# A change to a kernel

A Trainium2 kernel in raw Bass. Each change is traced through the code before it is run; then its result is given, and at the end why.

## The inputs

The reference program's inputs, by name, type and shape:

~~~text
L0_attn_a_x: float32 [4, 1024, 128]
L0_attn_a_Wqkv: float32 [384, 128]
L0_attn_a_bqkv: float32 [384]
L0_attn_a_Wo: float32 [128, 128]
L0_attn_a_bo: float32 [128]
L0_attn_b_W_in: float32 [2, 512, 128]
L0_attn_b_conv_w: float32 [2, 256, 4]
L0_attn_b_conv_b: float32 [2, 256]
L0_attn_b_W_x: float32 [2, 40, 256]
L0_attn_b_W_dt: float32 [2, 256, 8]
L0_attn_b_b_dt: float32 [2, 256]
L0_attn_b_A_log: float32 [2, 256, 16]
L0_attn_b_D: float32 [2, 256]
L0_attn_b_W_out: float32 [2, 128, 256]
L0_ffn_gate_weight: float32 [8, 128]
L0_ffn_shared_gate_up: float32 [1876, 128]
L0_ffn_shared_down: float32 [128, 938]
L0_ffn_experts_gate_up: float32 [8, 1876, 128]
L0_ffn_experts_down: float32 [8, 128, 938]
~~~

## The kernel

This version passes the check below. Parts that the changes do not touch are left out, as marked.

~~~python
from contextlib import ExitStack
import concourse.bass as bass
from concourse import mybir
import numpy as np
F32 = mybir.dt.float32
BF16 = mybir.dt.bfloat16
I32 = mybir.dt.int32
U32 = mybir.dt.uint32
ALU = mybir.AluOpType
ACT = mybir.ActivationFunctionType
AX = mybir.AxisListType
ds = bass.ds
P = 128
B, T, D = 4, 1024, 128
NT = B * T // P
TPB = T // P
EPS = 1e-5
H, HD = 16, 8
HG = 32 // HD
NG = H // HG
NW = P // 32
# ... lines 22 to 36 stand in the diff
QUARTERS = 4
IN_FLIGHT = 8
LATE = 2
COMBINED = 6
COMBINE_AFTER = 4
ROW = D + 1
NL, DI, NS, TAPS, RANK = 2, 256, 16, 4, 8
HALF = DI // P
STREAMS = 2
XR = 2 * NS + RANK
SEG = 512
def wait(eng, sem, value):
    if isinstance(value, int) and value <= 0:
        return
    eng.wait_ge(sem, value)
def hybrid_block_kernel(nc, a, out):
    ctx = ExitStack()
    with ctx:
        def sb(name, shape, dt=F32, scope=ctx):
            return scope.enter_context(nc.sbuf_tensor(name, shape, dt))
        def sem(name, scope=ctx):
# ... lines 58 to 64 stand in the diff
        row_stats = sb("row_stats", [P, NT, 6])
        apart = sb("apart", [P, NT])
        ones_tile = sb("ones_tile", [P, NT])
        all_ones = sb("all_ones", [P, P])
        before = sb("before", [P, P])
        ahead = sb("ahead", [P, E])
        tile_number = sb("tile_number", [P, SLOTS])
        tile_start = sb("tile_start", [P, SLOTS])
        token_row = sb("token_row", [P, 2 * NT], I32)
        nobody = sb("nobody", [P, ROW], I32)
        routed = [nc.dram_tensor(f"routed_{n}", (SLOTS * P, ROW), F32, kind="Internal").ap() for n in range(2)]
        expert_out = [nc.dram_tensor(f"expert_out_{n}", (2 * B * T + P, D), F32, kind="Internal").ap() for n in range(2)]
        x_in = sem("x_in")
        small_in = sem("small_in")
        experts_in = sem("experts_in")
        prefilled = sem("prefilled")
        def load_x(sp):
            x_d = a["x"].rearrange("(t p) d -> p t d", p=P)
            x_s = X[:].rearrange("p (t d) -> p t d", d=D)
# ... lines 84 to 94 stand in the diff
                sp.dma_start(dst[:], a[name]).then_inc(experts_in, 16)
            for n in range(E, -1, -1):
                load_expert(sp, n, experts_in)
        lodgers_in = sem("lodgers_in")
        row_summed = sem("row_summed")
        s_out = sem("s_out")
        summed = [0]
# ... lines 102 to 108 stand in the diff
            sp.wait_ge(s_nobody, 16)
            for dst in routed:
                sp.dma_start(dst.rearrange("(t p) r -> p t r", p=P), nobody[:].bitcast(F32).unsqueeze(1).to_broadcast([P, SLOTS, ROW])).then_inc(prefilled, 16)
        def row_sums(dve, t):
            dve.bn_stats(row_stats[:, ds(t, 1), :], X[:, ds(t * D, D)]).then_inc(row_summed, 1)
        def whole(x):
            return x
        def variances(dve, s_stats, s_var, of=whole, nth=1):
# ... lines 117 to 125 left out
            dve.scalar_tensor_tensor(gap, gap, 0.25, gap, ALU.mult, ALU.mult).then_inc(s_stats, 1)
            dve.wait_ge(s_stats, nth * 2)
            dve.tensor_tensor(var, var, gap, ALU.add).then_inc(s_var, 1)
        def inverses(dve, s_std, s_rstd, nth=1, of=whole):
            dve.wait_ge(s_std, nth)
            dve.reciprocal(of(rstd[:]), of(rstd[:])).then_inc(s_rstd, 1)
            dve.wait_ge(s_rstd, nth)
        def deviations(act, s_var, s_std, nth=1, of=whole):
            act.wait_ge(s_var, nth)
            act.activation(of(rstd[:]), of(rstd[:]), ACT.Sqrt).then_inc(s_std, 1)
        def layernorm(dve, dst, t):
            return dve.tensor_scalar(dst, X[:, ds(t * D, D)], mean[:, ds(t, 1)], rstd[:, ds(t, 1)], ALU.subtract, ALU.mult)
        def attention():
            scope = ExitStack()
            with scope:
                def tb(name, shape, dt=F32):
                    return sb(name, shape, dt, scope)
                def ts(name):
                    spent.append(sem("at_" + name, scope))
                    return spent[-1]
# ... lines 146 to 165 left out
                own = tb("own", [P, 2, 2, P])
                ysum = tb("ysum", [P, P])
                yT = tb("yT", [P, P])
                score_ps = scope.enter_context(nc.psum_tensor("score_ps", [P, NG, SEG], F32))
                turn_ps = scope.enter_context(nc.psum_tensor("turn_ps", [P, NG, P], F32))
                pv_ps = scope.enter_context(nc.psum_tensor("pv_ps", [P, 2, SEG], F32))
                qkv_ps = scope.enter_context(nc.psum_tensor("qkv_ps", [P, SEG], F32))
# ... lines 173 to 204 left out
                with nc.Block() as block:
                    @block.sync
                    def _(sp):
# ... lines 208 to 213 left out
                    def _(pool):
                        pool.wait_ge(small_in, SMALL)
                        def body(n, r):
# ... lines 217 to 236 left out
                    def _(act):
# ... lines 238 to 242 left out
                        def body(n, r):
# ... lines 244 to 288 left out
                    def _(dve):
# ... lines 290 to 298 left out
                        def body(n, r):
# ... lines 300 to 357 left out
                    def _(pe):
                        pe.wait_ge(small_in, SMALL)
                        spread_count, mask_count, turned_count = (pe.alloc_register(x) for x in ("spread_count", "mask_count", "turned_count"))
                        def products(r, half):
                            for g in range(half * NG // 2, (half + 1) * NG // 2):
                                for w in range(NW):
                                    for odd in range(2):
                                        mm = pe.matmul(pv_ps[32 * g:32 * g + 32, odd, 0:2 * P].rearrange("p (j c) -> p j c", j=2)[:, :, 32 * w:32 * w + 32],
# ... lines 366 to 369 left out
                        def v_of(r, windows, at):
                            for w in windows:
                                for odd in range(2):
                                    mm = pe.matmul(qkv_ps[64 * odd:64 * odd + 64, (at + w % 2) * P:(at + w % 2 + 1) * P], xnT[:, r % B, 32 * w:32 * w + KW],
                                                   wqkvT[:, 2 * D:3 * D], start=True, stop=True)
                            return mm
                        def body(n, r):
                            if alive(n, r + 1):
# ... lines 378 to 385 left out
                                for w in range(NW):
                                    for g in range(NG):
                                        mm = pe.matmul(score_ps[32 * w:32 * w + 32, g, 0:HG * KW], qT[32 * g:32 * g + 32, s, 32 * w:32 * w + 32],
# ... lines 389 to 396 left out
                            if alive(n, r - 1):
# ... lines 398 to 401 left out
                                for g in range(NG):
                                    mm = pe.transpose(turn_ps[:, g, :], probs[:, s, 2 * g:2 * g + 2, :].rearrange("p h k -> p (h k)"), ident[:])
                                mm.then_inc(s_turn, 1)
                            if alive(n, r + 2):
# ... lines 406 to 410 left out
                                mm = v_of(r + 2, (0, 1), 2)
                                mm.then_inc(s_qkv, 1)
                            if alive(n, r - 1):
# ... lines 414 to 417 left out
                                for g in range(NG):
                                    mm = pe.transpose(turn_ps[:, g, :], probs[:, s, H // 2 + 2 * g:H // 2 + 2 * g + 2, :].rearrange("p h k -> p (h k)"), ident[:])
                                mm.then_inc(s_turn, 1)
# ... lines 421 to 424 left out
                            if alive(n, r - 1):
# ... lines 426 to 429 left out
                                pe.wait_ge(s_turned, 2 * t + 2 if isinstance(t, int) else turned_count)
# ... lines 431 to 439 left out
                        run(pe.Fori, body)
        def ffn(n):
            scope = ExitStack()
            with scope:
                def tb(name, shape, dt=F32):
                    return sb(f"f{n}_" + name, shape, dt, scope)
                def ts(name):
# ... lines 447 to 455 stand in the diff
                        return sb(f"f{n}_" + name, shape, dt, inner)
                    scratch = tb("scratch", [P, LATE * SEG])
                    probs, rest, chosen, taken = (scratch[:, k * NT * E:(k + 1) * NT * E].rearrange("p (t e) -> p t e", e=E) for k in range(4))
                    top = tb("top", [P, NT])
                    next_top = tb("next_top", [P, NT])
                    red = tb("red", [P, NT])
                    many = tb("many", [P, max(E * NT, SLOTS * E)])
# ... lines 463 to 474 left out
                    place_i = tb("place_i", [P, 2, NT], I32)
                    expert_f = tb("expert_f", [P, SLOTS])
                    weights_at = tb("weights_at", [P, SLOTS // UNROLL + 1, UNROLL], I32)
                    xin = tb("xin", [P, 2, ROW])
# ... lines 479 to 511 stand in the diff
                                chunk(g, c, follows)
                                if isinstance(g, int):
                                    after(g, c)
                        group(groups[0], False)
# ... lines 516 to 520 left out
                    EARLY_GROUPS, LATE_GROUPS = range(GROUPS - LATE), range(GROUPS - LATE, GROUPS)
                    def run(fori, body, before=lambda m: None):
                        def turn(m):
                            before(m)
                            for i in range(UNROLL):
                                body(m * UNROLL + i, i % 2, i)
# ... lines 527 to 530 left out
                    def exists(t):
                        return not isinstance(t, int) or 0 <= t < SLOTS
                    with nc.Block() as block:
                        @block.vector
                        def _(dve):
                            count = [0]
                            def own(ins):
                                count[0] += 1
                                ins.then_inc(s_r, 1)
                                dve.wait_ge(s_r, count[0])
                            def per_token(x):
                                return x.unsqueeze(2).to_broadcast([P, NT, E])
                            variances(dve, s_stats, s_var)
# ... lines 544 to 550 stand in the diff
                            logits = xt_ps[:, 0:NT * E].rearrange("p (t e) -> p t e", e=E)
                            def shift():
                                dve.wait_ge(s_logit, 1)
                                own(dve.tensor_reduce(red[:], logits, AX.X, ALU.max))
                                dve.tensor_tensor(probs, logits, per_token(red[:]), ALU.subtract).then_inc(s_shift, 1)
                            def choose(it, best, choice):
                                own(dve.tensor_reduce(best[:], it[:], AX.X, ALU.max))
                                own(dve.tensor_tensor(chosen, it[:], per_token(best[:]), ALU.is_equal))
# ... lines 559 to 578 left out
                            def count_tiles():
                                dve.wait_ge(s_count, 1)
                                own(dve.tensor_copy(sums[:], count_ps[:, 1]))
                                for e in range(E):
                                    ins = dve.tensor_tensor_scan(upto[:, :, e], ones_tile[:], sums[:, :, e], 0.0, ALU.mult, ALU.add)
# ... lines 584 to 600 left out
                            def find_experts():
# ... lines 602 to 607 left out
                                full = SLOTS // UNROLL
                                by_turn = expert_f[:, 0:full * UNROLL].rearrange("p (m i) -> p m i", i=UNROLL)
                                dve.tensor_copy(weights_at[:, 0:full, :], by_turn)
                                dve.tensor_copy(weights_at[:, full, 0:SLOTS % UNROLL], expert_f[:, full * UNROLL:SLOTS]).then_inc(s_route, 1)
                            router = [normalise, choose_first, choose_second, shares, lambda: None, count_tiles, find_places, find_experts]
                            def chunk(g, c, follows):
# ... lines 614 to 618 left out
                                dve.tensor_tensor(acts[c % 2][w], gates[w, c % 2, :], up_half, ALU.mult).then_inc(s_hS, 1)
                                if follows and c == 2:
                                    end(g - 1)
                            def end(g):
                                dve.wait_ge(s_tS, g + 1)
                                dve.tensor_tensor(X[:, ds(g * SEG, SEG)], X[:, ds(g * SEG, SEG)], ta_ps[:], ALU.add).then_inc(s_xS, 1)
                            def beside(g, c):
                                if g == 0:
                                    if c + 2 < GROUPS:
                                        normalise_rows(c + 2)
                                    elif c == NC - 1:
                                        shift()
# ... lines 631 to 647 stand in the diff
                                    dve.wait_ge(s_back, k + 1)
                                    dve.tensor_copy(back_to[:, 1 - s:2 - s], back[:, 1 - s:2 - s])
                                    dve.wait_ge(s_down, t)
                                    dve.tensor_copy(yout[:, 1 - s, :], y_ps[:, 0:D]).then_inc(s_y, 1)
                            run(dve.Fori, body)
                            SHARES = [(j, g, w) for c in range(QUARTERS) for g, w in ((G0, w0), (G1, w1)) for j in range(c * NT // QUARTERS, (c + 1) * NT // QUARTERS)]
                            def combine(first, stop):
                                final = []
                                for j, g, w in SHARES[first:stop]:
# ... lines 657 to 659 left out
                                    ins = dve.scalar_tensor_tensor(X[:, j * D:(j + 1) * D], g[:, j, :], w[:, j:j + 1], X[:, j * D:(j + 1) * D],
                                                                   ALU.mult, ALU.add)
                                ins.then_inc(s_sum, 1)
# ... lines 663 to 675 left out
                        def _(act):
                            deviations(act, s_var, s_std)
                            def copy_columns(g):
                                act.wait_ge(s_turn, g + 1)
                                act.activation(cols[:, g * SEG:(g + 1) * SEG], (ta_ps, tb_ps)[g % 2][:], ACT.Copy).then_inc(s_cols, 1)
# ... lines 681 to 687 left out
                            def chunk(g, c, follows):
# ... lines 689 to 691 left out
                                act.activation(gates[chunk_rows(c), c % 2, :], up_ps[0:P if c < NC - 1 else ITAIL, 2 * (c % 2), :], ACT.Silu).then_inc(s_gS, 1)
                                if follows and c == 0:
                                    copy_out(g - 1)
                            def copy_out(g):
                                act.wait_ge(s_dS, g * NC + NC)
                                wait(act, s_tS, g)
                                act.activation(out_cols[:], y_ps[:], ACT.Copy).then_inc(s_yS, 1)
                            shared(act.Fori, chunk, copy_out, EARLY_GROUPS, beside)
                            act.wait_ge(s_route, 1)
                            act.activation(late_cols[:], cols[:, LATE_GROUPS[0] * SEG:GROUPS * SEG], ACT.Copy).then_inc(s_late, 1)
                            def next_columns(t, s):
                                act.wait_ge(s_tx, t + 1)
                                act.activation(xT[:, s, :], xt_ps[:, 0:P], ACT.Copy).then_inc(s_xT2, 1)
                            def body(t, s, i):
# ... lines 706 to 724 stand in the diff
                        @block.tensor
                        def _(pe):
                            pe.wait_ge(experts_in, EXPERTS_IN)
                            def turn(g):
# ... lines 729 to 735 stand in the diff
                                for t in range(g * GROUP, (g + 1) * GROUP):
                                    mm = pe.matmul(xt_ps[:, t * E:(t + 1) * E], cols[:, t * P:(t + 1) * P], gateT[:], start=True, stop=True)
                                if g == GROUPS - 1:
                                    mm.then_inc(s_logit, 1)
                            def beside(g, c):
                                if g == 0:
                                    if c + 1 < GROUPS:
                                        turn(c + 1)
# ... lines 744 to 748 left out
                            def chunk(g, c, follows):
                                k = g * NC + c
                                tokens = late_cols[:, (g - LATE_GROUPS[0]) * SEG:(g - LATE_GROUPS[0] + 1) * SEG] if isinstance(g, int) and g in LATE_GROUPS else cols[:, ds(g * SEG, SEG)]
                                wait(pe, s_hS, k - 1)
                                if c < NC - 1:
# ... lines 754 to 760 stand in the diff
                                elif follows:
                                    down(g - 1, NC - 1)
                                if follows and c == 1:
                                    turn_out(g - 1)
                            def down(g, c):
# ... lines 766 to 768 left out
                                pe.wait_ge(s_hS, g * NC + (c + 1))
                                pe.matmul(y_ps[:], experts[w, DOWN_AT + c * D:DOWN_AT + (c + 1) * D], acts[c % 2][w], start=(c == 0), stop=(c == NC - 1), skip_group_check=True).then_inc(s_dS, 1)
                            def turn_out(g):
                                pe.wait_ge(s_yS, g + 1)
                                wait(pe, s_xS, g)
                                for i in range(GROUP):
                                    mm = pe.transpose(ta_ps[:, i * P:(i + 1) * P], out_cols[:, i * P:(i + 1) * P], ident[:])
                                mm.then_inc(s_tS, 1)
                            def end(g):
                                down(g, NC - 1)
                                turn_out(g)
                            turn(0)
                            pe.wait_ge(s_cols, 1)
# ... lines 782 to 791 stand in the diff
                                if not isinstance(m, int) or m > 0:
                                    where[-1] = nc.tensor.snap(tile_before, min_val=0, max_val=(E - 1) * EXPERT)
                                found_tiles = UNROLL if not isinstance(m, int) or m < SLOTS // UNROLL else SLOTS % UNROLL
                                _, found = nc.values_load_multi_w_load_instructions(weights_at[0:1, ds(m, 1), 0:found_tiles], engines=[mybir.EngineType.PE], min_val=0, max_val=(E - 1) * EXPERT)
                                where.update(enumerate(found))
                            def turn_in(t, s):
                                pe.wait_ge(s_xin[s], (t - s) * 8 + 16)
                                pe.transpose(xt_ps[:, 0:P], xin[:, s, 0:D], ident[:]).then_inc(s_tx, 1)
# ... lines 800 to 838 stand in the diff
                            pe.wait_ge(s_late, 1)
                            pe.wait_ge(s_y, SLOTS)
                            shared(pe.Fori, chunk, end, LATE_GROUPS)
                        @block.sync
                        def _(sp):
                            if n == 0:
                                for used in spent:
                                    sp.sem_clear(used)
# ... lines 847 to 849 left out
                            for k in range(IN_FLIGHT):
                                sp.wait_ge(s_sent[k], 2 * NT // IN_FLIGHT * 16)
                            def load(k, s):
                                wait(sp, s_back, k - 1)
                                wait(sp, s_tx, k - 1)
                                sp.dma_start(xin[:, s, :], routed[n][ds(k * P, P), :]).then_inc(s_xin[s], 16)
# ... lines 856 to 859 left out
                            for q in range(2):
                                sp.wait_ge(s_home[q], (SLOTS + 1 - q) // 2 * 16)
                            for c in range(QUARTERS):
                                for q, g in enumerate((G0, G1)):
                                    j = slice(c * NT // QUARTERS, (c + 1) * NT // QUARTERS)
                                    sp.dma_start(g[:, j, :],
                                                 expert_out[n][q * B * T:(q + 1) * B * T, :].rearrange("(t p) d -> p t d", p=P)[:, j, :]).then_inc(s_g[c], 16)
                            if n == 1:
                                for c in range(QUARTERS):
                                    j = slice(c * NT // QUARTERS, (c + 1) * NT // QUARTERS)
                                    sp.wait_ge(s_sum, -(-2 * j.stop // COMBINED))
                                    if c == QUARTERS - 1:
                                        sp.wait_ge(s_xS, GROUPS)
                                    sp.dma_start(out.rearrange("(t p) d -> p t d", p=P)[:, j, :], X[:].rearrange("p (t d) -> p t d", d=D)[:, j, :]).then_inc(s_out, 16)
                                sp.wait_ge(s_out, 16 * QUARTERS)
# ... lines 875 to 885 stand in the diff
                            pool.wait_ge(s_route, 1)
                            for k in range(2 * NT):
# ... lines 888 to 894 stand in the diff
                                pool.reg_add(result, result, 1)
                                if not isinstance(k, int):
                                    pool.reg_mov(stored, (k + s) * 8)
                                pool.wait_ge(s_route, 1)
                                pool.wait_ge(s_y, result)
# ... lines 900 to 909 stand in the diff
                def tb(name, shape, dt=F32):
                    return sb("m_" + name, shape, dt, scope)
                def ts(name):
                    return sem("m_" + name, scope)
                C = T // SEG
                HIST = TAPS - 1
                RING, DECAYS, B_RING, C_RING, SEEN = 4, 8, 4, 2, 4
# ... lines 917 to 941 left out
                xT = lodge(at, B * T)
                at += B * T
                hT = lodge(at, STREAMS * T).rearrange("p (s t) -> p s t", s=STREAMS)
# ... lines 945 to 962 left out
                ps = scope.enter_context(nc.psum_tensor("m_ps", [P, 8, SEG], F32))
                Y = ps[:, 0:2, :]
                PB = ps[:, 2:2 + B_RING, :]
                PC = ps[:, 2 + B_RING, :]
                SIDE = ps[:, 7, :]
# ... lines 968 to 975 left out
                s_drive, s_decay, s_c_sb, s_state, s_seen, s_y = ts("drive"), ts("decay"), ts("c_sb"), ts("state"), ts("seen"), ts("y")
                first_weights = [(in_wT[:], "m_inT"), (taps[:], "m_taps"), (conv_b[:], "m_conv_b"), (skip[:], "m_skip"), (decay[:], "m_A_log")]
                weights = [(gateT_w[:], "m_gateT"),
# ... lines 979 to 1001 left out
                def run(fori, prepare, step, beside=lambda j: None):
# ... lines 1003 to 1008 left out
                    with fori(0, B // STREAMS) as p:
                        with fori(0, C) as c:
                            turn = p * C + c
                            where = lambda bs, m: p * (STREAMS * TPB * m) + c * (SEG // P * m) + bs * TPB * m
# ... lines 1013 to 1020 left out
                with nc.Block() as block:
                    @block.sync
                    def _(sp):
# ... lines 1024 to 1028 left out
                    def _(pe):
                        pe.sem_inc(s_acc, SEEN)
                        pe.sem_inc(s_turn, 2)
                        def turn(j):
                            pe.wait_ge(s_xT, j + 1)
                            pe.wait_ge(s_ln, j + 1)
                            for i in range(SEG // P):
                                mm = pe.transpose(ps[:, 4 + j % 2, i * P:(i + 1) * P], xn[:, j % 2, i * P:(i + 1) * P], ident[:])
                            mm.then_inc(s_turn, 1)
# ... lines 1038 to 1049 left out
                        def prepare(n, l, s, unit, turn, c):
# ... lines 1051 to 1054 left out
                            if n == ROWS_AT:
                                pe.wait_ge(s_silu, unit + 1)
                                for h in range(HALF):
                                    mm = pe.matmul(SIDE[0:XR], x_w[:, l * HALF + h, :], u(s)[:, h, :], start=(h == 0), stop=(h == HALF - 1))
# ... lines 1059 to 1063 left out
                        def accumulate(g, n):
                            pe.wait_ge(s_seen, g + (RING + 1))
                            for h in range(HALF):
                                mm = pe.matmul(Y[:, h, :], ident[:], seen[:, n % SEEN, h, :], start=False, stop=(n == NS - 1), skip_group_check=True)
                            mm.then_inc(s_acc, 1)
                        def step(n, i, unit, turn, c, where):
# ... lines 1070 to 1095 left out
                            if n == HEAD - 1 and where:
# ... lines 1097 to 1099 left out
                                if bl < NL - 1:
                                    for h in range(HALF):
                                        mm = pe.matmul(SIDE, out_w[:, bl * HALF + h, :], z(bs)[:, h, :], start=(h == 0), stop=(h == HALF - 1))
# ... lines 1103 to 1109 left out
                    def _(act):
# ... lines 1111 to 1114 left out
                        def columns(j):
                            s, c, q = chunk_of(j)
                            at = (s * B + q) * SEG
                            act.wait_ge(s_turn, j + 3)
                            act.activation(xT[:, at:at + SEG], ps[:, 4 + j % 2, :], ACT.Copy).then_inc(s_xT, 1)
# ... lines 1120 to 1191 left out
                    def _(pool):
# ... lines 1193 to 1214 left out
                    def _(dve):
# ... lines 1216 to 1221 left out
                        def beside(j):
                            dve.wait_ge(s_turn, j + 1)
                            dve.wait_ge(s_added, j + 1)
                            for i in range(SEG // P):
                                ins = layernorm(dve, xn[:, j % 2, i * P:(i + 1) * P], j * (SEG // P) + i)
# ... lines 1227 to 1258 left out
                        def step(n, i, unit, turn, c, where):
# ... lines 1260 to 1270 left out
                            for h in range(HALF):
                                dve.wait_ge(s_state, g * 2 + (h + (DECAYS - 2) * HALF + 1))
                                dve.tensor_tensor(drive[:, n % 2, h, :], delta_u[:, s, h, :], PB[:, n % B_RING, :], ALU.mult).then_inc(s_drive, 1)
                            dve.wait_ge(s_seen, g + 1)
                            for h in range(HALF):
                                dve.wait_ge(s_drive, g * 2 + (h + B_RING * HALF + 1))
                                dve.wait_ge(s_decay, g * 2 + (h + 1))
                                dve.tensor_tensor_scan(state[:, n % RING, h, :], dA[:, n % DECAYS, h, :], drive[:, n % 2, h, :], first[:, s, h, n:n + 1], ALU.mult, ALU.add).then_inc(s_state, 1)
                            if n == HEAD - 1 and where:
                                before_, bl, bs = ending(i, unit)
                                if bl == NL - 1:
                                    dve.wait_ge(s_side, side_out(before_) + 1)
                                    dve.tensor_tensor(X[:, ds(where(bs, P), SEG)], X[:, ds(where(bs, P), SEG)], SIDE, ALU.add).then_inc(s_side_read, 1)
# ... lines 1284 to 1294 left out
def lay_out(v):
    f = lambda n: np.asarray(v[n], np.float32)
    c = np.ascontiguousarray
    o = {}
    o["x"] = c(f("L0_attn_a_x").reshape(B * T, D))
    o["wqkvT"] = c(f("L0_attn_a_Wqkv").T)
# ... lines 1301 to 1313 stand in the diff
    o["m_inT"] = c(w_in[:, :DI].transpose(2, 0, 1).reshape(D, NL * DI))
    o["m_gateT"] = c(w_in[:, DI:].transpose(2, 0, 1).reshape(D, NL * DI))
    o["m_taps"], o["m_conv_b"] = chan(f("L0_attn_b_conv_w")), chan(f("L0_attn_b_conv_b"))
    w_x = f("L0_attn_b_W_x")
    o["m_xT"] = chan(np.concatenate([w_x[:, RANK:], w_x[:, :RANK]], 1).transpose(0, 2, 1))
    o["m_dtT"] = c(f("L0_attn_b_W_dt").transpose(2, 0, 1).reshape(RANK, NL * DI))
# ... lines 1320 to 1350 left out
~~~

## The check

Each version is built for the chip and then run in the instruction-level simulator with its race detector on. The run must end, and the outputs must be finite and agree with the reference within bounds. A version can fail by a data race, a semaphore race, a deadlock, NaN or inf, wrong values, a read of memory that it has not written, or a refusal by the build. The simulator fills memory that was never written with NaN and refuses most reads of bytes that still belong to an earlier tile.

## Change 1, to the kernel above

~~~diff
--- before.py
+++ after.py
@@ -22,15 +22,14 @@
 KW = 64
 MASKED = -1e30
 E, I = 8, 938
-GU = 2 * I
-IA = 512
-IB = I - IA
-CA, CB = IA // P, -(-IB // P)
-ITAIL = IB - (CB - 1) * P
-NC = CA + CB
+NC = -(-I // P)
+FULL = (NC - 1) * P
+ITAIL = I - FULL
+TAIL_AT = 64
+TAIL = TAIL_AT + ITAIL
+GU = 2 * FULL + TAIL
 EXPERT = GU + NC * D
-SHARED_TAIL = 64
-SHARED_GU = 2 * (NC - 1) * P + SHARED_TAIL + ITAIL
+CA = 4
 LODGERS = 8
 SLOTS = 2 * NT + E - 1
 UNROLL = 4
@@ -58,7 +57,7 @@
             return scope.enter_context(nc.semaphore(name))
         X = sb("X", [P, NT * D])
         ident = sb("ident", [P, P])
-        experts = sb("experts", [P, E * EXPERT + SHARED_GU + NC * D])
+        experts = sb("experts", [P, (E + 1) * EXPERT])
         gateT = sb("gateT", [P, E])
         mean = sb("mean", [P, NT])
         rstd = sb("rstd", [P, NT])
@@ -84,11 +83,7 @@
             for n in range(4):
                 sp.dma_start(x_s[:, n * 8:(n + 1) * 8, :], x_d[:, n * 8:(n + 1) * 8, :]).then_inc(x_in, 16)
         def load_expert(sp, n, done):
-            at, width, tail = n * EXPERT, SHARED_GU if n == E else GU, SHARED_TAIL if n == E else 0
-            sp.dma_start(experts[:, at:at + width], a["gate_up"][:, n * GU:n * GU + width]).then_inc(done, 16)
-            body = experts[:, at + width:at + width + NC * D]
-            sp.dma_start(body[:, 0:(NC - 1) * D], a["down"][:, n * (NC - 1) * D:(n + 1) * (NC - 1) * D]).then_inc(done, 16)
-            sp.dma_start(body[tail:tail + ITAIL, (NC - 1) * D:NC * D], a["down_tail"][:, n * D:(n + 1) * D]).then_inc(done, 16)
+            sp.dma_start(experts[:, n * EXPERT:(n + 1) * EXPERT], a["experts"][:, n * EXPERT:(n + 1) * EXPERT]).then_inc(done, 16)
         def load_experts(sp):
             sp.dma_start(gateT[:], a["gateT"]).then_inc(experts_in, 16)
             for dst, name in shapes:
@@ -102,7 +97,7 @@
         spent = []
         shapes = [(ones_tile, "ones_tile"), (all_ones, "all_ones"), (before, "before"), (ahead, "ahead"),
                   (tile_number, "tile_number"), (tile_start, "tile_start"), (token_row, "token_row")]
-        EXPERTS_IN = 16 * (1 + len(shapes) + 3 * (E + 1))
+        EXPERTS_IN = 16 * (1 + len(shapes) + E + 1)
         s_nobody = sem("s_nobody")
         def prefill(sp):
             sp.dma_start(nobody[:], a["nobody"]).then_inc(s_nobody, 16)
@@ -447,9 +442,10 @@
                     return sem(f"f{n}_" + name, scope)
                 def pb(name, shape):
                     return inner.enter_context(nc.psum_tensor(f"f{n}_" + name, shape, F32))
-                rows = tb("rows", [P, NT, 2, ROW])
+                rows = tb("rows", [P, 2, NT, ROW])
                 cols = tb("cols", [P, NT * P])
-                G0, G1 = rows[:, :, 0, 0:D], cols[:].rearrange("p (t d) -> p t d", d=D)
+                G0, G1 = rows[:, 0, :, 0:D], cols[:].rearrange("p (t d) -> p t d", d=D)
+                weights = rows[:, 1].rearrange("p t r -> p (t r)")[:, 0:2 * GU].rearrange("p (s f) -> p s f", s=2)
                 inner = ExitStack()
                 with inner:
                     def tb(name, shape, dt=F32):
@@ -479,33 +475,35 @@
                     back = tb("back", [P, 2], I32)
                     back_to = tb("back_to", [P, 2], I32)
                     xT = tb("xT", [P, 2, P])
-                    gated = tb("gated", [P, I])
-                    inner_h = tb("inner_h", [P, I])
-                    hTA = tb("hTA", [P, 2, CA * P])
-                    hTB = tb("hTB", [P, CB * P])
+                    gated = tb("gated", [P, NC * P])
+                    hT = tb("hT", [P, 2, NC * P])
+                    out_cols = tb("out_cols", [P, SEG])
                     yout = tb("yout", [P, 2, D])
                     up_ps = pb("up_ps", [P, 4, SEG])
                     ta_ps, tb_ps, xt_ps, y_ps = (pb(x, [P, SEG]) for x in ("ta_ps", "tb_ps", "xt_ps", "y_ps"))
+                    GATE_A, UP_A, GATE_B, UP_B = (up_ps[:, k, :] for k in range(4))
+                    A, B_, Z = slice(0, CA * P), slice(CA * P, FULL), slice(FULL, NC * P)
+                    WB, WZ = FULL - CA * P, slice(FULL - CA * P, FULL - CA * P + P)
+                    GATE_Z, LOW, HIGH = up_ps[0:ITAIL, 2, WZ], slice(0, ITAIL), slice(TAIL_AT, TAIL)
                     s_stats, s_var, s_std, s_rstd = ts("stats"), ts("var"), ts("std"), ts("rstd")
                     s_ln, s_turn, s_cols, s_logit = ts("ln"), ts("turn"), ts("cols"), ts("logit")
                     s_r, s_shift, s_rexp, s_taken, s_count, s_route = (ts(x) for x in ("r", "shift", "rexp", "taken", "count", "route"))
                     s_copied, s_sent = ts("copied"), [ts(f"sent{k}") for k in range(IN_FLIGHT)]
                     s_xin, s_tx, s_xT2 = [ts("xin0"), ts("xin1")], ts("tx"), ts("xT")
-                    s_upA, s_upB, s_gA, s_gB, s_hA, s_hB = (ts(x) for x in ("upA", "upB", "gA", "gB", "hA", "hB"))
-                    s_tA, s_tB, s_cA, s_cB, s_down, s_y = (ts(x) for x in ("tA", "tB", "cA", "cB", "down", "y"))
+                    s_upA, s_upB, s_gA, s_gB, s_gZ, s_hA, s_hB = (ts(x) for x in ("upA", "upB", "gA", "gB", "gZ", "hA", "hB"))
+                    s_weights, s_down, s_y = (ts(x) for x in ("weights", "down", "y"))
                     s_upS, s_gS, s_hS, s_dS = (ts(x) for x in ("upS", "gS", "hS", "dS"))
                     s_yS, s_tS, s_xS, s_late, s_sum = (ts(x) for x in ("yS", "tS", "xS", "late", "sum"))
                     s_back, s_home, s_g = ts("back"), [ts("home0"), ts("home1")], [ts(f"g{c}") for c in range(QUARTERS)]
                     GROUP = SEG // P
                     GROUPS = NT // GROUP
                     COUNT_AFTER = 4
-                    gates = hTA
-                    acts = [gated[:, 0:SEG], inner_h[:, 0:SEG]]
-                    out_cols = hTB
+                    gates = gated[:].rearrange("p (k t) -> p k t", k=2)
+                    acts = [hT[:, 0, 0:SEG], hT[:, 1, 0:SEG]]
                     late_cols = scratch
-                    GU_AT, DOWN_AT = E * EXPERT, E * EXPERT + SHARED_GU
+                    GU_AT, DOWN_AT = E * EXPERT, E * EXPERT + GU
                     def chunk_rows(c):
-                        return slice(0, P) if c < NC - 1 else slice(SHARED_TAIL, SHARED_TAIL + ITAIL)
+                        return slice(0, P) if c < NC - 1 else HIGH
                     def shared(fori, chunk, end, groups, after=lambda g, c: None):
                         def group(g, follows):
                             for c in range(NC):
@@ -544,7 +542,7 @@
                             inverses(dve, s_std, s_rstd)
                             def normalise_rows(g):
                                 for t in range(g * GROUP, (g + 1) * GROUP):
-                                    ins = layernorm(dve, rows[:, t, 0, 0:D], t)
+                                    ins = layernorm(dve, rows[:, 0, t, 0:D], t)
                                 ins.then_inc(s_ln, 1)
                             normalise_rows(0)
                             normalise_rows(1)
@@ -631,17 +629,18 @@
                                 else:
                                     router[c]()
                             shared(dve.Fori, chunk, end, EARLY_GROUPS, beside)
+                            dve.memset(hT[:, :, Z], 0.0)
                             def body(t, s, i):
                                 if exists(t):
-                                    wait(dve, s_tA, t)
                                     dve.wait_ge(s_gA, t + 1)
-                                    dve.tensor_tensor(inner_h[:, 0:IA], gated[:, 0:IA], up_ps[:, 1, 0:IA], ALU.mult).then_inc(s_hA, 1)
+                                    dve.tensor_tensor(hT[:, s, A], gated[:, A], UP_A, ALU.mult).then_inc(s_hA, 1)
                                     dve.wait_ge(s_xin[s], (t - s) * 8 + 16)
                                     wait(dve, s_y, t - 1)
                                     dve.tensor_copy(back[:, s:s + 1], xin[:, s, D:ROW].bitcast(I32)).then_inc(s_back, 1)
-                                    wait(dve, s_tB, t)
                                     dve.wait_ge(s_gB, t + 1)
-                                    dve.tensor_tensor(inner_h[:, IA:I], gated[:, IA:I], up_ps[:, 3, 0:IB], ALU.mult).then_inc(s_hB, 1)
+                                    dve.tensor_tensor(hT[:, s, B_], gated[:, B_], UP_B[:, 0:WB], ALU.mult)
+                                    dve.wait_ge(s_gZ, t + 1)
+                                    dve.tensor_tensor(hT[HIGH, s, Z], gated[HIGH, Z], up_ps[HIGH, 2, WZ], ALU.mult).then_inc(s_hB, 1)
                                 if exists(t - 1):
                                     k = t - 1
                                     wait(dve, s_home[1 - s], (k - (1 - s)) * 8)
@@ -706,19 +705,13 @@
                                 if exists(t):
                                     wait(act, s_hA, t)
                                     act.wait_ge(s_upA, t + 1)
-                                    act.activation(gated[:, 0:IA], up_ps[:, 0, 0:IA], ACT.Silu).then_inc(s_gA, 1)
-                                if exists(t - 1):
-                                    act.wait_ge(s_tB, t)
-                                    act.activation(hTB[:, 0:(CB - 1) * P], tb_ps[:, 0:(CB - 1) * P], ACT.Copy)
-                                    act.activation(hTB[0:ITAIL, (CB - 1) * P:CB * P], tb_ps[0:ITAIL, (CB - 1) * P:CB * P], ACT.Copy).then_inc(s_cB, 1)
-                                if exists(t):
+                                    act.activation(gated[:, A], GATE_A, ACT.Silu).then_inc(s_gA, 1)
+                                    if exists(t + 1):
+                                        next_columns(t + 1, 1 - s)
                                     wait(act, s_hB, t)
                                     act.wait_ge(s_upB, t + 1)
-                                    act.activation(gated[:, IA:I], up_ps[:, 2, 0:IB], ACT.Silu).then_inc(s_gB, 1)
-                                    if exists(t + 1):
-                                        next_columns(t + 1, 1 - s)
-                                    act.wait_ge(s_tA, t + 1)
-                                    act.activation(hTA[:, s, :], ta_ps[:], ACT.Copy).then_inc(s_cA, 1)
+                                    act.activation(gated[:, B_], GATE_B[:, 0:WB], ACT.Silu).then_inc(s_gB, 1)
+                                    act.activation(gated[HIGH, Z], GATE_Z, ACT.Silu).then_inc(s_gZ, 1)
                             next_columns(0, 0)
                             run(act.Fori, body)
                             shared(act.Fori, chunk, copy_out, LATE_GROUPS)
@@ -729,7 +722,7 @@
                                 wait(pe, s_cols, g - 1)
                                 pe.wait_ge(s_ln, g + 1)
                                 for i in range(GROUP):
-                                    mm = pe.transpose((ta_ps, tb_ps)[g % 2][:, i * P:(i + 1) * P], rows[:, g * GROUP + i, 0, 0:D], ident[:])
+                                    mm = pe.transpose((ta_ps, tb_ps)[g % 2][:, i * P:(i + 1) * P], rows[:, 0, g * GROUP + i, 0:D], ident[:])
                                 mm.then_inc(s_turn, 1)
                             def logits(g):
                                 pe.wait_ge(s_cols, g + 1)
@@ -754,7 +747,7 @@
                                     for bank, at in ((0, c * P), (1, (NC - 1 + c) * P)):
                                         mm = pe.matmul(up_ps[:, 2 * (c % 2) + bank, :], experts[:, GU_AT + at:GU_AT + at + P], tokens, start=True, stop=True)
                                 else:
-                                    mm = pe.matmul(up_ps[0:SHARED_TAIL + ITAIL, 2 * (c % 2), :], experts[:, DOWN_AT - SHARED_TAIL - ITAIL:DOWN_AT], tokens, start=True, stop=True)
+                                    mm = pe.matmul(up_ps[0:TAIL, 2 * (c % 2), :], experts[:, DOWN_AT - TAIL:DOWN_AT], tokens, start=True, stop=True)
                                 mm.then_inc(s_upS, 1)
                                 if c:
                                     down(g, c - 1)
@@ -782,10 +775,14 @@
                             shared(pe.Fori, chunk, end, EARLY_GROUPS, beside)
                             def columns(where, rows, at, width):
                                 return experts[0:rows, where + at:where + at + width] if isinstance(where, int) else experts[0:rows, ds(where + at, width)]
-                            def up(t, s, half, at, width, where):
-                                for bank, off in ((2 * half, 0), (2 * half + 1, I)):
-                                    mm = pe.matmul(up_ps[:, bank, 0:width], xT[:, s, :], columns(where, P, off + at, width), start=True, stop=True)
+                            def up(t, s, chunks):
+                                for c in chunks:
+                                    bank, col = (0, c * P) if c < CA else (2, (c - CA) * P)
+                                    for k, at in ((0, c * P), (1, FULL + c * P)):
+                                        mm = pe.matmul(up_ps[:, bank + k, col:col + P], weights[:, s, at:at + P], xT[:, s, :], start=True, stop=True)
                                 return mm
+                            def up_tail(s):
+                                return pe.matmul(up_ps[0:TAIL, 2, WZ], weights[:, s, 2 * FULL:GU], xT[:, s, :], start=True, stop=True)
                             where = {}
                             tile_before = pe.alloc_register(f"f{n}_tile_before")
                             def find(m):
@@ -800,39 +797,27 @@
                             def body(t, s, i):
                                 if exists(t):
                                     pe.wait_ge(s_xT2, t + 1)
+                                    pe.wait_ge(s_weights, t + 1)
                                     wait(pe, s_hA, t)
-                                    up(t, s, 0, 0, IA, where[i]).then_inc(s_upA, 1)
-                                if exists(t - 1):
-                                    pe.wait_ge(s_hB, t)
-                                    wait(pe, s_cB, t - 1)
-                                    for c in range(CB):
-                                        w = P if c < CB - 1 else ITAIL
-                                        mm = pe.transpose(tb_ps[0:w, c * P:(c + 1) * P], inner_h[:, IA + c * P:IA + c * P + w], ident[:])
-                                    mm.then_inc(s_tB, 1)
-                                if exists(t):
-                                    up(t, s, 1, IA, IB, where[i]).then_inc(s_upB, 1)
+                                    up(t, s, range(CA)).then_inc(s_upA, 1)
                                     if exists(t + 1):
                                         turn_in(t + 1, 1 - s)
-                                    wait(pe, s_cA, t)
-                                    pe.wait_ge(s_hA, t + 1)
-                                    for c in range(CA):
-                                        mm = pe.transpose(ta_ps[:, c * P:(c + 1) * P], inner_h[:, c * P:(c + 1) * P], ident[:])
-                                    mm.then_inc(s_tA, 1)
+                                    wait(pe, s_hB, t)
+                                    up(t, s, range(CA, NC - 1))
+                                    up_tail(s).then_inc(s_upB, 1)
                                 if exists(t - 1):
                                     wait(pe, s_y, t - 1)
-                                    pe.wait_ge(s_cB, t)
-                                    pe.wait_ge(s_cA, t)
+                                    pe.wait_ge(s_hA, t)
+                                    pe.wait_ge(s_hB, t)
                                     for c in range(NC):
-                                        w = P if c < NC - 1 else ITAIL
-                                        lhs = hTA[0:w, 1 - s, c * P:(c + 1) * P] if c < CA else hTB[0:w, (c - CA) * P:(c - CA + 1) * P]
-                                        rhs = columns(where[i - 1], w, GU + c * D, D)
-                                        mm = pe.matmul(y_ps[:, 0:D], lhs, rhs, start=(c == 0), stop=(c == NC - 1))
+                                        rhs = columns(where[i - 1], P, GU + c * D, D)
+                                        mm = pe.matmul(y_ps[:, 0:D], hT[:, 1 - s, c * P:(c + 1) * P], rhs, start=(c == 0), stop=(c == NC - 1))
                                     mm.then_inc(s_down, 1)
                                 if i == UNROLL - 1 and exists(t):
                                     pe.reg_mov(tile_before, where[i])
                             pe.wait_ge(s_route, 1)
                             if n:
-                                pe.wait_ge(lodgers_in, 16 * 3 * LODGERS)
+                                pe.wait_ge(lodgers_in, 16 * LODGERS)
                             turn_in(0, 0)
                             pe.wait_ge(s_xS, GROUPS - LATE)
                             run(pe.Fori, body, find)
@@ -875,11 +860,11 @@
                         @block.gpsimd
                         def _(pool):
                             for q in range(2):
-                                pool.tensor_copy(rows[:, :, q, D:ROW].bitcast(I32), token_row[:, q * NT:(q + 1) * NT].unsqueeze(2))
+                                pool.tensor_copy(rows[:, q, :, D:ROW].bitcast(I32), token_row[:, q * NT:(q + 1) * NT].unsqueeze(2))
                             for g in range(NT // GROUP):
                                 pool.wait_ge(s_ln, g + 1)
                                 of = slice(g * GROUP, (g + 1) * GROUP)
-                                ins = pool.tensor_copy(rows[:, of, 1, 0:D], rows[:, of, 0, 0:D])
+                                ins = pool.tensor_copy(rows[:, 1, of, 0:D], rows[:, 0, of, 0:D])
                             ins.then_inc(s_copied, 1)
                             pool.wait_ge(s_copied, 1)
                             pool.wait_ge(prefilled, 32)
@@ -888,7 +873,7 @@
                                 j, q = divmod(k, 2)
                                 wait(pool, s_sent[k % IN_FLIGHT], k // IN_FLIGHT * 16)
                                 pool.indirect_dma_start(routed[n], bass.IndirectOffsetOnAxis(ap=place_i[:, q, j:j + 1].bitcast(U32), axis=0),
-                                                        rows[:, j, q, :], None).then_inc(s_sent[k % IN_FLIGHT], 16)
+                                                        rows[:, q, j, :], None).then_inc(s_sent[k % IN_FLIGHT], 16)
                             result, stored = (pool.alloc_register(f"f{n}_{x}") for x in ("result", "stored"))
                             pool.reg_mov(result, 0)
                             def home(k, s):
@@ -900,10 +885,29 @@
                                 wait(pool, s_home[1 - s], (k + s) * 8 if isinstance(k, int) else stored)
                                 pool.indirect_dma_start(expert_out[n], bass.IndirectOffsetOnAxis(ap=back_to[:, s:s + 1].bitcast(U32), axis=0),
                                                         yout[:, s, :], None).then_inc(s_home[s], 16)
-                            home(0, 0), home(1, 1)
-                            with pool.Fori(1, SLOTS // 2) as m:
-                                home(m * 2, 0), home(m * 2 + 1, 1)
-                            home(SLOTS - 1, 0)
+                            for k in range(IN_FLIGHT):
+                                pool.wait_ge(s_sent[k], 2 * NT // IN_FLIGHT * 16)
+                            if n:
+                                pool.wait_ge(lodgers_in, 16 * LODGERS)
+                            else:
+                                pool.wait_ge(experts_in, EXPERTS_IN)
+                            def fetch(t, s, where):
+                                wait(pool, s_upB, t - 1)
+                                pool.tensor_copy(weights[:, s, :], experts[:, ds(where, GU)]).then_inc(s_weights, 1)
+                            def turn(m):
+                                found_tiles = UNROLL if not isinstance(m, int) or m < SLOTS // UNROLL else SLOTS % UNROLL
+                                _, found = nc.values_load_multi_w_load_instructions(weights_at[0:1, ds(m, 1), 0:found_tiles], engines=[mybir.EngineType.Pool], min_val=0, max_val=(E - 1) * EXPERT)
+                                for i, where in enumerate(found):
+                                    t = m * UNROLL + i
+                                    fetch(t, i % 2, where)
+                                    if not isinstance(t, int) or t >= 2:
+                                        home(t - 2 - i % 2, i % 2)
+                            turn(0)
+                            with pool.Fori(1, SLOTS // UNROLL) as m:
+                                turn(m)
+                            turn(SLOTS // UNROLL)
+                            for t in range(SLOTS - 2, SLOTS):
+                                home(t - t % 2, t % 2)
         def mamba():
             scope = ExitStack()
             with scope:
@@ -1301,13 +1305,14 @@
     o["bqkv"] = c(f("L0_attn_a_bqkv").reshape(3, D).T)
     o["woT"] = c(f("L0_attn_a_Wo").T)
     o["bo"] = c(f("L0_attn_a_bo").reshape(1, D))
-    gu = f("L0_ffn_experts_gate_up").transpose(2, 0, 1).reshape(D, E * GU)
-    gate, up = np.split(f("L0_ffn_shared_gate_up").T, 2, 1)
-    full, space = (NC - 1) * P, np.zeros((D, SHARED_TAIL - ITAIL), np.float32)
-    o["gate_up"] = np.concatenate([gu, gate[:, :full], up[:, :full], gate[:, full:], space, up[:, full:]], 1)
-    dn = np.concatenate([f("L0_ffn_experts_down"), f("L0_ffn_shared_down")[None]]).transpose(0, 2, 1)
-    o["down"] = c(dn[:, :(NC - 1) * P].reshape(E + 1, NC - 1, P, D).transpose(2, 0, 1, 3).reshape(P, -1))
-    o["down_tail"] = c(dn[:, (NC - 1) * P:].transpose(1, 0, 2).reshape(ITAIL, -1))
+    gate_up = np.concatenate([f("L0_ffn_experts_gate_up"), f("L0_ffn_shared_gate_up")[None]]).transpose(0, 2, 1)
+    gate, up = np.split(gate_up, 2, 2)
+    space = np.zeros((E + 1, D, TAIL_AT - ITAIL), np.float32)
+    down = np.concatenate([f("L0_ffn_experts_down"), f("L0_ffn_shared_down")[None]]).transpose(0, 2, 1)
+    full = down[:, :FULL].reshape(E + 1, NC - 1, P, D).transpose(0, 2, 1, 3).reshape(E + 1, P, FULL)
+    tail = np.zeros((E + 1, P, D), np.float32)
+    tail[:, TAIL_AT:TAIL] = down[:, FULL:]
+    o["experts"] = c(np.concatenate([gate[..., :FULL], up[..., :FULL], gate[..., FULL:], space, up[..., FULL:], full, tail], 2).transpose(1, 0, 2).reshape(P, -1))
     o["gateT"] = c(f("L0_ffn_gate_weight").T)
     chan = lambda x: c(x.reshape(NL, HALF, P, -1).transpose(2, 0, 1, 3).reshape(P, -1))
     w_in = f("L0_attn_b_W_in")
~~~

### Trace

1. The hunks, in the diff's order:
- Constants: NC = 8, FULL = 896, ITAIL = 42, TAIL_AT = 64, TAIL = 106, GU = 1898, EXPERT = 2922, CA = 4.
- `experts` is one layout for nine experts, loaded by one DMA each; EXPERTS_IN = 16 * 17 = 272.
- `rows` becomes [P, 2, NT, ROW]; `weights` aliases `rows[:, 1]`.
- `gated`, `hT` and `out_cols` replace `inner_h`, `hTA` and `hTB`; semaphores `gZ` and `weights` are added, and `tA`, `tB`, `cA`, `cB` go.
- DVE: memset of `hT[:, :, Z]`, then products in `up_ps` banks 1, 3 and 2.
- ACT: Silu of A, B and Z; its transpose copies go.
- PE: up products come out transposed; the down product uses `hT`.
- `lodgers_in` target becomes 128.
- Pool: `rows` indices, then `fetch` interleaved with `home`.
- Host: one `experts` array.

2. Layout. Each expert holds gate 896, up 896, tail 106 (gate 42, space 22, up 42), then down 7 * 128 and a tail block of 128. That is 1898 + 1024 = 2922. The host's concatenation has this order, with `tail[64:106]` set and zeros elsewhere. The shared expert reads gate at c*P, up at (7 + c)*P and its tail at `DOWN_AT - TAIL`, which match. The largest `where` is 7 * 2922 = 20454, inside 26298 columns.

3. Space. `experts` goes from 26122 to 26298 floats, 704 B more. The old four FFN buffers take 938 + 938 + 1024 + 512 = 3412 floats, the new three 1024 + 2048 + 512 = 3584, 688 B more. Growth is 1392 B per partition. Several allocations are left out, so the total cannot be formed; this stays a small risk.

4. Does `weights` fit its alias, and who else still reads those bytes? `rows[:, 1]` has 32 * 129 = 4128 floats, and 2 * 1898 = 3796 fit. Its earlier readers are the odd scatters. Pool waits for each `s_sent[k]` at 64 / 8 * 16 = 128, so all 64 scatters have landed before the first fetch. G0 is `rows[:, 0]`, disjoint from `weights`. The alias is clean.

5. Fetch slots. `fetch(t)` waits `s_upB` at t - 1, then writes slot t % 2. For t = 0 and 1 there is no wait; for t = 2 it is 1, meaning tile 0 is finished; for t = 70 it is 69, meaning tiles up to 68 are. The increment sits on `up_tail`, the last matmul to read the slot, and the Trainium skill's TensorE page says matmuls complete in program order. PE waits `s_weights` at t + 1 before reading. Expert bytes come after `experts_in` 272 when n = 0 and `lodgers_in` 128 when n = 1, both full totals given one DMA per expert. The lodgers' loading calls are left out.

6. Up product. For c = 0..3 banks 0 and 1 get columns c*P; for c = 4..6 banks 2 and 3 get columns 0..383; the tail gets `up_ps[0:106, 2, 384:512]`. Every product is one matmul with start=True and disjoint columns, so clearing written-bits harms no accumulation. The result is [intermediate, token], which is what the down product needs as its stationary operand.

7. Could two engines meet in a bank? PE's A products for t wait `s_hA` at t, after ACT read bank 0 and DVE bank 1. Its B products wait `s_hB` at t, carried by DVE's Z product, which follows `s_gZ`. During B, DVE may read bank 3 while ACT reads bank 2; DVE touches bank 2 only after `s_gZ`. No pair shares a bank.

8. Operands of Z. ACT reads PSUM partitions 0..41 and writes SBUF 64..105, the shift the shared tail already makes. DVE then has `gated[64:106]` and `up_ps[64:106]`, one PSUM input, both starting in quadrant 2. The write goes to `hT[64:106, s, Z]`.

9. Is any part of `hT` read unwritten? The down product reads all 128 partitions of eight chunks. A and B are written in full; Z is zeroed over both slots and every partition by the memset, then partitions 64..105 are filled. The memset precedes the signalled product on the same DVE queue. Shared `acts` use columns 0..511 only, so the memset overlaps no shared read. Covered.

10. Reuse of `hT` and `gated`. DVE writes slot s for t after `s_gA` t + 1, hence after `s_upA` t + 1; PE issued the down product of t - 2 in body(t - 1), earlier. `gated` A waits `s_hA` t, and B and Z wait `s_hB` t. At t = 0 `s_upA` 1 follows PE's last shared `down`, which waited on every early `s_hS`. The late shared groups start after `s_y` 71. Ordered at both ends.

11. Can Pool block the ring? Pool's order is fetch(0), fetch(1), fetch(2), home of tile 0, fetch(3), home of tile 1. Tile 0's home needs `s_y` 1, which DVE gives in body(1), needing only fetch(1). Tile 1's home needs body(2), already fetched. In the middle, fetch(t) needs upB(t - 2), and DVE's copy in body(t) needs the home of t - 3, issued before fetch(t). Counts: 2 + 16 * 4 + 3 + 2 = 71. No cycle.

12. The arguments of `home`. Formerly tile 1 was `home(1, 1)`, waiting `s_home[0]` at 16. Now i = 3 at t = 3 gives `home(0, 1)`, a wait at 8; t = 5 gives `home(2, 1)`, 24 where tile 3 formerly waited for 32; the last odd call `home(68, 1)` waits 552 instead of 560. Even tiles keep full values. Does this drop an order? The wait keeps consecutive scatters into `expert_out` apart. At 8 or 24 only the immediately preceding even tile's DMA can carry the semaphore past the value: it goes 0, 16, 32. If that DMA's increment of 16 arrives as one step, the wait opens at the same moment as before.

13. The Trainium skill's DMA page says that on the chip an intermediate value does not tell which bytes have landed, so there the thresholds are weak. Reuse of `yout` and `back_to` does not lean on them: DVE's own wait `(k - (1 - s)) * 8` is 16, 32 and so on. Padding rows written by two tiles would be exposed if the check counts partial increments. The printed lines do not settle that.

14. Forecast. Layout, banks, slots and counts close. The riskiest new access is Pool's overwrite of `rows[:, 1]`, closed by the eight `s_sent` waits and by `s_upB`. The odd thresholds in `home` are the main doubt, with unformed space behind it. A pass is more likely than a race reported on `expert_out`.

Verdict before the run: it passes the check (chance of passing: 66 in 100).

### Result

The version failed with a data race.

~~~text
RaceCondition: Single-core race (core 0)
WRITE(f0_hT) without proper synchronization with prior op WRITE(f0_hT) which is DVE instruction #514, but this WRITE is only synchronized with DVE instructions through #513.
Prior Instruction I-2416 : DVE Memset out=[dt.float32@f0_hT_set+896:[[2048, 128], [1024, 2], [1, 128]]] mode=Const constant=0 
Current Instruction I-2424 : DVE TensorTensor wait:S[f0_gZ]>=1 out=[dt.float32@f0_hT_set+131968:[[2048, 42], [1, 128]]] in=[dt.float32@f0_gated_set+66432:[[1024, 42], [1, 128]], dt.float32@f0_up_ps_set+132480:[[2048, 42], [1, 128]]] op=AluOpType.mult  update:S[f0_hB]++1
~~~

## Why change 1 failed

Another version passed the same check. Against the failing version:

~~~diff
--- before.py
+++ after.py
@@ -629,7 +629,7 @@
                                 else:
                                     router[c]()
                             shared(dve.Fori, chunk, end, EARLY_GROUPS, beside)
-                            dve.memset(hT[:, :, Z], 0.0)
+                            own(dve.memset(hT[:, :, Z], 0.0))
                             def body(t, s, i):
                                 if exists(t):
                                     dve.wait_ge(s_gA, t + 1)
@@ -901,13 +901,13 @@
                                     t = m * UNROLL + i
                                     fetch(t, i % 2, where)
                                     if not isinstance(t, int) or t >= 2:
-                                        home(t - 2 - i % 2, i % 2)
+                                        home(t - 2, i % 2)
                             turn(0)
                             with pool.Fori(1, SLOTS // UNROLL) as m:
                                 turn(m)
                             turn(SLOTS // UNROLL)
                             for t in range(SLOTS - 2, SLOTS):
-                                home(t - t % 2, t % 2)
+                                home(t, t % 2)
         def mamba():
             scope = ExitStack()
             with scope:
~~~

The uncovered pair is two writes on the Vector engine. `dve.memset(hT[:, :, Z], 0.0)` (I-2416, DVE #514) signals nothing. The first `dve.tensor_tensor(hT[HIGH, s, Z], ...)` (I-2424) rewrites partitions 64 to 105 of slot 0.

Its waits at t = 0 are on `s_gA`, `s_xin[0]`, `s_gB` and `s_gZ`. None can carry the memset: `wait(act, s_hA, t)` and `wait(act, s_hB, t)` are skipped at 0, so ACT has waited on nothing DVE signalled after it. The message says the same: synchronised "only … through #513". The rule, that queue order alone does not order two overlapping writes on the Vector engine, comes from the message.

`own(dve.memset(...))` gives the memset an increment of `s_r` and makes DVE wait for it before the body. That is a real completion wait.

On a chip the old form is likely harmless (not run). The Trainium skill's VectorE page gives a model in which an instruction whose output starts in another quadrant than the last SBUF output is held until all earlier Vector instructions finish. The output starts at partition 64, after the B product's output at partition 0, and three Vector operations also lie between. Its `s_hB` increment therefore follows the memset too.

The trace in hindsight. Step 9 went wrong. It quoted the right pair and closed it with "The memset precedes the signalled product on the same DVE queue", taking queue order for completion order. It asked only whether bytes were unwritten, not whether the two writes overlapped without a semaphore. The printed code showed it: the memset has neither `then_inc` nor `own`, while `own` stands in the same block, and all of ACT's DVE waits in body(0) are at value 0.

Steps 12 and 13 found a second weakness, which the passing version removes: `home(t - 2, i % 2)` and `home(t, t % 2)` restore 16, 32 and 560 where 8, 24 and 552 stood. Step 12's numbers recount correctly. The Trainium skill's DMA page says only the full count of 16 shows that the data landed, so those waits did not prove the preceding scatter complete on a chip. Whether the checker would have reported them was not run, since the memset pair stopped the run.

To carry over. When a change adds a memset under a buffer that later instructions of the same engine partly rewrite, look for a semaphore that carries the memset's completion to the first rewrite, and run the first trip, where waits at value 0 vanish.
